# A change to a kernel

A Trainium2 kernel in raw Bass. Each change is traced through the code before it is run; then its result is given, and at the end why.

## The inputs

From the reference program:

~~~python
kernel_name = 'mk_xattn_ffn_d1_seqx_r8_7d802f'
~~~

The reference program's inputs, by name, type and shape:

~~~text
x: float32 [8, 56, 128]
ctx_768: float32 [8, 1500, 96]
L0_xattn_Wq: float32 [128, 512]
L0_xattn_Wk: float32 [96, 512]
L0_xattn_Wv: float32 [96, 512]
L0_xattn_Wout: float32 [512, 128]
L0_xattn_bout: float32 [128]
L0_ffn_clip_x: float32 [1]
L0_ffn_clip_down: float32 [1]
L0_ffn_w_gate: float32 [352, 128]
L0_ffn_w_up: float32 [352, 128]
L0_ffn_w_down: float32 [128, 352]
~~~

## The kernel

This version passes the check below. Parts that the changes do not touch are left out, as marked.

~~~python
import concourse.bass as bass
from concourse import mybir
from contextlib import ExitStack
F32 = mybir.dt.float32
F32R = mybir.dt.float32r
BF16 = mybir.dt.bfloat16
I8 = mybir.dt.int8
ACT = mybir.ActivationFunctionType
ALU = mybir.AluOpType
AX = mybir.AxisListType
B, S, D = 8, 56, 128
M, C = 1500, 96
H, DH = 8, 64
F = 352
KT = 125
T = M // KT
HQ = H * S
G = 4
GQ = HQ // G
MC = 500
NM = M // MC
CHUNKS = G * NM
PAIRS = B // 2
TOK = 2 * S
ALLTOK = B * S
LAG = 3
LO_POOL = tuple(range(0, T, 2))
LO_DVE = tuple(range(1, T, 2))
HALF_T = T // 2
THIRD_T = T // 3
FIRST_CHUNK_PLAN = (0, 0, 1, 0, 1, 2, 2, 2, 2, 2)
FULL_HEADS = 2
LOOP_QUERIES = ((4, 5), (6,), (7,))
HP = H // 2
RING = 4
SCALE = DH ** -0.5
EPS = 1e-5
QMAX = 127.0
CTX_ROWS = (slice(0, 112), slice(112, KT))
PACKED = [(g, j) for g in range(2) for j in range(3)]
HALVES = [slice(0, ALLTOK // 2), slice(ALLTOK // 2, ALLTOK)]
FT = [(0, 128), (128, 128), (256, 96)]
def chunks_at(b, t):
    if t >= T - 2:
        return [(b + 2, t - (T - 2))] if b + 2 < B else []
    if b + 1 >= B:
        return []
    if b == 0:
        return [(1, c) for c in range(sum(FIRST_CHUNK_PLAN[:t]), sum(FIRST_CHUNK_PLAN[:t + 1]))]
    if b == B - 2:
        return [(b + 1, c) for c in ((2, 3) if t == 0 else (t + 3,) if t + 3 < CHUNKS else ())]
    return [(b + 1, t + 2)]
def lo_before(n, tiles):
    return len(tiles) * (n // T) + sum(t < n % T for t in tiles)
def program(nc, x_d, ctxT_d, ctx_d, wqkT_d, wvT_d, wout_d, misc_d, wg_d, wu_d, wd_d, out_d):
    stack = ExitStack()
    with stack:
        def sb(name, shape, dt=F32):
            return stack.enter_context(nc.sbuf_tensor(name, shape, dt))
        def ps(name, cols=512, dt=F32):
            return stack.enter_context(nc.psum_tensor(name, [128, cols], dt))
        def sem(name):
            return stack.enter_context(nc.semaphore(name))
        ident = sb("ident", [128, 128])
        ident16 = sb("ident16", [128, 128], BF16)
        wqkT = sb("wqkT", [2 * DH, HP, D + C])
# ... lines 67 to 86 left out
        stats2, mv2 = sb("stats2", [TOK, 6]), sb("mv2", [TOK, 2])
        veps2, rstd2, nt2 = sb("veps2", [TOK, 1]), sb("rstd2", [TOK, 1]), sb("nt2", [TOK, 1])
        late_stats, late_mv = sb("late_stats", [TOK, 6]), sb("late_mv", [TOK, 2])
        shift2 = sb("shift2", [TOK, 1])
        late_veps, late_rstd, late_nt = sb("late_veps", [TOK, 1]), sb("late_rstd", [TOK, 1]), sb("late_nt", [TOK, 1])
        late_x, late_max = sb("late_x", [TOK, D]), sb("late_max", [TOK, 1])
        q_hi = sb("q_hi", [C + 1, B, HQ], F32R)
# ... lines 94 to 102 left out
        e_full = sb("e_full", [KT, RING, HQ])
# ... lines 104 to 130 left out
        hs = sb("hs", [128, 3])
        h8 = sb("h8", [128, 3, ALLTOK], I8)
        hq = sb("hq", [128, 3, ALLTOK], BF16)
        x1T, y = sb("x1T", [D, ALLTOK]), sb("y", [D, ALLTOK])
        warm = sb("warm", [1, 2])
        filler = sb("filler", [128, 1], BF16)
        q_full = [buf[0:C, j, TOK:ALLTOK] for buf in (silu, hh) for j in range(3)]
        p_sw = ps("p_sw", 2 * 512)
        p_m = ps("p_m", NM * 512)
        p_n = ps("p_n", NM * 512)
        p_s = [p_sw[:, 512 * i:512 * i + 512] for i in range(2)]
        p_mb = [p_m[:, 512 * i:512 * i + 512] for i in range(NM)]
        p_nb = [p_n[:, 512 * i:512 * i + 512] for i in range(NM)]
        p_o, p_x = p_nb[0:2], p_nb[2]
        q_banks = [p_s[1], p_s[0], p_mb[0], p_mb[1], p_o[1], p_mb[2], p_mb[1], p_o[1]]
        qk_banks = [p_s, p_nb[0:2], p_s, p_s]
        first_q = [bank[0:C, 2 * TOK * k:2 * TOK * (k + 1)] for bank in (p_x, p_s[1]) for k in range(2)]
        g0_banks = [p_x, p_o[1]]
        g_banks = [None, p_x, p_s[1]]
        u0_banks = [p_mb[0], p_s[0]]
        u2_banks = [p_mb[2], p_o[0]]
        u_banks = p_mb
        xh_banks = [p_o[0], p_s[1]]
        y_banks = [p_o[0], p_o[1]]
        names = """
            x0_loaded x_loaded vo_loaded misc_loaded ffn_loaded filler_made warm_made ident_made consts_made ones_made minus_made minus_copied
            ln_step ln0_step pow_made xn_made xn3_made xnT_made xnT_copied wqk_made wqk_copied wvo_made wvo_copied clip_exp clip_step
            first_q_made first_q_hi_made first_q_full_made ctxT0_hi_made ctxT0_rest_made ctxT1_hi_made first_ctxT_lo_made first_ctx_hi_made
            first_q_lo_made first_max_made xn0_made shift_made xb_made q_made q_hi_made q_full_made q_lo_made last_q_lo_made row_made ctxT_hi_made ctxT_lo_made ctx_hi_made ctx_lo_made
            max_scored chunk_max_made max_made scored exp_made lo_made lo_dve_made pv_done norm_step attn_made last_attn_made
            projected x1_made x1_kept ln2_step veps2_made pow2_made x_centred xh_made inverted inv_second inv_third late_x_made last_centred shift2_made late_projected late_kept late_step late_veps_made late_pow late_xh_made
            w_step w_quantised sig_spread wT_made wT_copied
            xhT_made x1T_made x1T_copied xmax3_step xmax_step xmax_spread xscale_made x8_made x_quantised
            gate_made up_made up2_made silu_made h_made last_h_made h_step hmax_ready hmax_spread hs_made
            h8_made h1_quantised h_quantised y_made y_step out_stored""".split()
        sems = {n: sem(n) for n in names}
        s = type("Sems", (), sems)
        qk_loaded = [sem(f"qk_loaded{k}") for k in range(3)]
# ... lines 169 to 173 left out
        block = stack.enter_context(nc.Block())
        def pair0(tile, heads):
            return tile[0:C, 0:2, heads.start * S:heads.stop * S].rearrange("p b (h i) -> p h b i", i=S)
        def by_batch(bank):
            return bank.rearrange("p (h b i) -> p h b i", b=2, i=S)
        def key_piece(k):
            return slice(k * MC, (k + 1) * MC)
        def wait_ctxT_hi(eng, b, k):
            if b == 0 and k == 0:
                eng.wait_ge(s.ctxT0_hi_made, 1)
            elif b == 0:
                eng.wait_ge(s.ctxT0_rest_made, k)
            elif b == 1:
                eng.wait_ge(s.ctxT1_hi_made, k + 1)
            else:
                eng.wait_ge(s.ctxT_hi_made, NM * (b - 2) + k + 1)
        def wait_ctxT_lo(eng, b):
            if b == 0:
                eng.wait_ge(s.first_ctxT_lo_made, NM)
            else:
                eng.wait_ge(s.ctxT_lo_made, NM * b)
        def wait_ctxT_in(eng, b):
            if b % 2:
                eng.wait_ge(ctxT_loaded[1], 16 * (b // 2 + 1))
            else:
                eng.wait_ge(ctxT_loaded[0], 16 * (b // 2))
        @block.sync
        def _(sp):
            def load_ctxT(b):
                sp.dma_start(ctxT_in[b % 2][:, :], ctxT_d[b, :, :]).then_inc(ctxT_loaded[b % 2], 16)
            def load_ctx(b):
                for rows in CTX_ROWS:
                    sp.dma_start(ctx_in[b % 2][rows, :, :].rearrange("k t c -> k (t c)"), ctx_d[b, rows, :])\
                        .then_inc(ctx_loaded[b % 2], 16)
            def move_max(b, g):
                sp.wait_ge(s.max_made, G * (b - 1) + g + 1)
                sp.dma_start(q_hi[C:C + 1, b, g * GQ:(g + 1) * GQ].bitcast(F32),
                             maxima[b % 2][:, g:g + 1]).then_inc(max_moved[b % 2], 16)
            sp.dma_start(x_in[:, 0, :], x_d[:, 0, :]).then_inc(s.x0_loaded, 16)
            for j in range(2):
                sp.dma_start(wqkT[:, j, :], wqkT_d[:, j, :]).then_inc(qk_loaded[j], 16)
            for k in range(NM):
                sp.dma_start(ctxT_in[0][:, key_piece(k)], ctxT_d[0, :, key_piece(k)]).then_inc(first_ctxT_loaded[k], 16)
            sp.dma_start(wqkT[:, 2:HP, :], wqkT_d[:, 2:HP, :]).then_inc(qk_loaded[2], 16)
            sp.wait_ge(first_ctxT_loaded[1], 16)
            load_ctxT(1)
            load_ctx(0)
            sp.wait_ge(s.minus_made, 1)
            for p in range(1, 3):
                sp.dma_start(ctxT_hi[p][C:C + 1, :].bitcast(F32), ctxT_hi[0][C:C + 1, :].bitcast(F32)).then_inc(s.minus_copied, 16)
            for g in range(G - 2):
                sp.wait_ge(s.first_max_made, g + 1)
                sp.dma_start(q_hi[C:C + 1, 0, g * GQ:(g + 1) * GQ].bitcast(F32), maxima[0][:, g:g + 1])\
                    .then_inc(max_moved[0], 16)
            wait_ctxT_lo(sp, 0)
            load_ctx(1)
            load_ctxT(2)
            sp.dma_start(wvT[:, :, :], wvT_d).then_inc(s.vo_loaded, 16)
            sp.dma_start(wout[:, :, :], wout_d).then_inc(s.vo_loaded, 16)
            sp.dma_start(misc[:, :], misc_d).then_inc(s.misc_loaded, 16)
            sp.dma_start(wg[:, 0:2, :], wg_d[0:256, :].rearrange("(t p) h -> p t h", p=128)).then_inc(s.ffn_loaded, 16)
            sp.dma_start(wg[0:96, 2, :], wg_d[256:F, :]).then_inc(s.ffn_loaded, 16)
            sp.dma_start(wu[:, 0:2, :], wu_d[0:256, :].rearrange("(t p) h -> p t h", p=128)).then_inc(s.ffn_loaded, 16)
            sp.dma_start(wu[0:96, 2, :], wu_d[256:F, :]).then_inc(s.ffn_loaded, 16)
            sp.dma_start(wd[:, :], wd_d).then_inc(s.ffn_loaded, 16)
            for b in range(B - 1):
                for g in range(G):
                    move_max(b + 1, g)
                if b + 2 < B:
                    sp.wait_ge(s.ctx_lo_made, 3 * (b + 1))
                    load_ctx(b + 2)
                if b + 3 < B:
                    wait_ctxT_lo(sp, b + 1)
                    load_ctxT(b + 3)
            sp.wait_ge(s.y_step, 2)
            sp.dma_start(out_d[:, HALVES[0]], y[:, HALVES[0]]).then_inc(s.out_stored, 16)
            sp.wait_ge(s.out_stored, 32)
        @block.gpsimd
        def _(pool):
# ... lines 253 to 270 left out
            pool.wait_ge(s.pow_made, 2)
            three = slice(1, PAIRS)
            pool.tensor_tensor(nt[:, three], rstd[:, three], rstd[:, three], ALU.mult).then_inc(s.pow_made, 1)
            pool.wait_ge(s.pow_made, 3)
            pool.tensor_tensor(nt[:, three], nt[:, three], veps[:, three], ALU.mult).then_inc(s.pow_made, 1)
            pool.wait_ge(s.pow_made, 4)
            pool.tensor_scalar(nt[:, three], nt[:, three], 3.0, None, ALU.subtract).then_inc(s.pow_made, 1)
            pool.wait_ge(s.pow_made, 5)
            pool.tensor_tensor(rstd[:, three], nt[:, three], rstd[:, three], ALU.mult).then_inc(s.pow_made, 1)
            pool.wait_ge(s.pow_made, 6)
            pool.tensor_tensor(nt[:, three], minus_mean[:, three], rstd[:, three], ALU.mult).then_inc(s.shift_made, 1)
            pool.wait_ge(s.shift_made, 1)
            pool.tensor_scalar(xn[:, 3, :], x_in[:, 3, :], mv[:, 3, 0:1], rstd[:, 3:4], ALU.subtract, ALU.mult).then_inc(s.xn3_made, 1)
            pool.wait_ge(s.ctxT0_hi_made, 1)
            pool.wait_ge(s.ctxT0_rest_made, 2)
            for k in range(NM):
                pool.tensor_tensor(ctxT_lo[0][:, key_piece(k)], ctxT_in[0][:, key_piece(k)], ctxT_hi[0][0:C, key_piece(k)],
                                   ALU.subtract).then_inc(s.first_ctxT_lo_made, 1)
            pool.wait_ge(s.first_q_full_made, 3)
            def split_first_q_lo(b):
                pool.tensor_tensor(q_lo[:, b, :], e_full[0:C, b, :], q_hi[0:C, b, :], ALU.subtract)\
                    .then_inc(s.first_q_lo_made, 1)
                pool.wait_ge(s.first_q_lo_made, b + 1)
            split_first_q_lo(0)
            pool.wait_ge(ctx_loaded[0], 32)
            pool.tensor_copy(ctx_hi[0][:, :, 0:C], ctx_in[0][:, :, :]).then_inc(s.first_ctx_hi_made, 1)
            pool.wait_ge(s.first_ctx_hi_made, 1)
            def split_q_lo(h):
                pool.wait_ge(s.q_full_made, h + 1)
                pool.tensor_tensor(q_lo[:, 2:B, h * S:(h + 1) * S],
                                   q_full[h].rearrange("p (b i) -> p b i", i=S),
                                   q_hi[0:C, 2:B, h * S:(h + 1) * S], ALU.subtract).then_inc(s.q_lo_made, 1)
                pool.wait_ge(s.q_lo_made, h + 1)
            def split_ctxT_lo(b, k):
                wait_ctxT_hi(pool, b, k)
                if k == 0 and b >= 2:
                    pool.wait_ge(s.scored, T * (b - 1))
                pool.tensor_tensor(ctxT_lo[b % 2][:, key_piece(k)], ctxT_in[b % 2][:, key_piece(k)],
                                   ctxT_hi[b % 3][0:C, key_piece(k)], ALU.subtract).then_inc(s.ctxT_lo_made, 1)
                pool.wait_ge(s.ctxT_lo_made, NM * (b - 1) + k + 1)
            def split_ctx_lo(b, k):
                if b:
                    pool.wait_ge(s.ctx_hi_made, 2 * (b - 1) + (1 if k == 0 else 2))
                if k == 0 and b >= 2:
                    pool.wait_ge(s.pv_done, T * (b - 1))
                tiles = slice(k * THIRD_T, (k + 1) * THIRD_T)
                pool.tensor_tensor(ctx_lo[b % 2][:, tiles, :], ctx_in[b % 2][:, tiles, :], ctx_hi[b % 2][:, tiles, 0:C],
                                   ALU.subtract).then_inc(s.ctx_lo_made, 1)
                pool.wait_ge(s.ctx_lo_made, 3 * b + k + 1)
# ... lines 320 to 375 left out
            pool.tensor_scalar(late_nt[:, :], late_rstd[:, :], late_rstd[:, :], late_veps[:, :], ALU.mult, ALU.mult)\
                .then_inc(s.late_pow, 1)
            pool.wait_ge(s.veps2_made, PAIRS - 1)
            pool.tensor_tensor(rstd2[:, :], veps2[:, :], minus_half[:, 0:1], ALU.pow).then_inc(s.pow2_made, 1)
            pool.wait_ge(s.silu_made, 3)
            pool.wait_ge(s.up2_made, 1)
            pool.tensor_tensor(hh[0:96, 2, HALVES[1]], silu[0:96, 2, HALVES[1]], up2[:, HALVES[1]], ALU.mult)\
                .then_inc(s.last_h_made, 1)
        @block.scalar
        def _(act):
            act.wait_ge(s.warm_made, 1)
            act.activation(warm[:, :], warm[:, :], ACT.Exp)
            act.dma_start(x_in[:, 1:PAIRS, :], x_d[:, 1:PAIRS, :]).then_inc(s.x_loaded, 16)
            def copy_wqk(j, banks):
                act.wait_ge(s.wqk_made, j + 1)
                act.activation(wqk[:, :, j, :], banks[:, 0:1024].rearrange("d (k c) -> d k c", k=2)[:, :, 0:C], ACT.Copy)\
                    .then_inc(s.wqk_copied, 1)
            def split_first_q(g):
                act.wait_ge(s.first_q_made, g + 1)
                heads = slice(2 * g, 2 * g + 2)
                act.activation(pair0(q_hi, heads), by_batch(first_q[g]), ACT.Copy).then_inc(s.first_q_hi_made, 1)
                act.activation(pair0(e_full, heads), by_batch(first_q[g]), ACT.Copy).then_inc(s.first_q_full_made, 1)
            copy_wqk(0, p_sw)
            act.wait_ge(s.xnT_made, 1)
            act.activation(xnT[:, 0:TOK], p_mb[2][:, 0:TOK], ACT.Copy, scale=-0.5).then_inc(s.xnT_copied, 1)
            split_first_q(0)
            copy_wqk(1, p_n)
            def normalised(p):
                act.activation(xn[:, p, :], x_in[:, p, :], ACT.Identity, bias=nt[:, p:p + 1], scale=rstd[:, p:p + 1])\
                    .then_inc(s.xn_made, 1)
            split_first_q(1)
            act.wait_ge(s.wqk_made, 3)
            act.activation(wqk[:, :, 2:HP, :].rearrange("d k j c -> d k (j c)"),
                           p_sw[:, 0:1024].rearrange("d (k c) -> d k c", k=2)[:, :, 0:2 * C], ACT.Copy).then_inc(s.wqk_copied, 1)
            act.wait_ge(s.shift_made, 1)
            normalised(1)
            normalised(2)
            act.wait_ge(s.first_q_made, G)
            for g in range(2, G):
                act.activation(pair0(q_hi, slice(2 * g, 2 * g + 2)), by_batch(first_q[g]), ACT.Copy).then_inc(s.first_q_hi_made, 1)
            act.wait_ge(s.xnT_made, 2)
            act.activation(xnT[:, TOK:ALLTOK], p_s[0][:, 0:ALLTOK - TOK], ACT.Copy, scale=-0.5).then_inc(s.xnT_copied, 1)
            act.activation(pair0(e_full, slice(4, H)), by_batch(p_s[1][0:C, 0:HQ]), ACT.Copy).then_inc(s.first_q_full_made, 1)
            def row_copy():
                act.wait_ge(s.row_made, 1)
                act.activation(q_hi[C:C + 1, 0, 2 * GQ:HQ], p_mb[2][C:C + 1, 2 * GQ:HQ], ACT.Copy).then_inc(max_moved[0], 32)
            def split_q(h):
                q_psum = q_banks[h][0:C, TOK:ALLTOK]
                act.wait_ge(s.q_made, h + 1)
                act.activation(q_hi[0:C, 2:B, h * S:(h + 1) * S], q_psum.rearrange("p (b i) -> p b i", i=S), ACT.Copy)\
                    .then_inc(s.q_hi_made, 1)
                if h < FULL_HEADS:
                    act.activation(q_full[h], q_psum, ACT.Copy).then_inc(s.q_full_made, 1)
            def ctxT1_hi(k):
                if k == 0:
                    wait_ctxT_in(act, 1)
                act.activation(ctxT_hi[1][0:C, key_piece(k)], ctxT_in[1][:, key_piece(k)], ACT.Copy)\
                    .then_inc(s.ctxT1_hi_made, 1)
            ctxT1_hi(0)
# ... lines 435 to 439 left out
            def split_ctxT_hi(b, k):
                if k == 0:
                    wait_ctxT_in(act, b)
                    if b >= 3:
                        act.wait_ge(s.scored, T * (b - 2))
                act.activation(ctxT_hi[b % 3][0:C, key_piece(k)], ctxT_in[b % 2][:, key_piece(k)], ACT.Copy)\
                    .then_inc(s.ctxT_hi_made, 1)
            def split_ctx_hi(b, k):
                if k == 0:
                    act.wait_ge(ctx_loaded[b % 2], 32 * (b // 2 + 1))
                    if b >= 2:
                        act.wait_ge(s.pv_done, T * (b - 1))
                tiles = slice(k * HALF_T, (k + 1) * HALF_T)
                act.activation(ctx_hi[b % 2][:, tiles, 0:C], ctx_in[b % 2][:, tiles, :], ACT.Copy)\
                    .then_inc(s.ctx_hi_made, 1)
            for n in range(T * B):
# ... lines 456 to 460 left out
                if b == 2 and t in (1, 2, 5):
                    j = t // 2
                    act.activation(wvo[C:128, :, j, :], wvo[32 * j:32 * j + 32, :, 3, :], ACT.Copy).then_inc(s.wvo_copied, 1)
                if b == 1 and t == 2:
                    act.wait_ge(s.misc_loaded, 16)
# ... lines 466 to 474 left out
                else:
                    if b == 1 and t == 11:
                        act.wait_ge(s.wvo_made, 1)
                        for par, bank in enumerate((p_o[0], p_x)):
                            act.activation(wvo[0:C, :, par::2, :], bank[0:C, 0:HP * D].rearrange("p (g j c) -> p g j c", g=2, c=D),
                                           ACT.Copy).then_inc(s.wvo_copied, 1)
                    if n == LO_DVE[0]:
                        act.wait_ge(s.first_max_made, G)
# ... lines 483 to 499 left out
            for k in range(2):
                blocks = slice(k * (HQ // 64), (k + 1) * (HQ // 64))
                act.wait_ge(s.inverted, k + 1)
                act.activation(inv_t[32:64, blocks], inv_t[0:32, blocks], ACT.Copy).then_inc(s.inv_second, 1)
            act.wait_ge(s.late_projected, 1)
            act.activation(x1[:, PAIRS - 2, :], p_o[0][0:TOK, 0:D], ACT.Copy).then_inc(s.late_kept, 1)
            act.activation(warm[:, :], sig127[0:1, :], ACT.Silu)
            act.wait_ge(s.shift2_made, 1)
            act.activation(x1_now[:, :], p_x[0:TOK, 0:D], ACT.Identity, bias=shift2[:, :], scale=0.5)\
                .then_inc(s.last_centred, 1)
            for k, dst in enumerate((wgT[:, :], wuT[:, :], wdT[:, :, :])):
                src = p_mb[k].bitcast(BF16)
                if k == 2:
                    act.wait_ge(s.late_x_made, 1)
                    act.wait_ge(s.late_pow, 3)
                    act.activation(xh[:, PAIRS - 2, :], late_x[:, :], ACT.Copy, scale=late_rstd[:, :]).then_inc(s.late_xh_made, 1)
                act.wait_ge(s.wT_made, k + 1)
                if k < 2:
                    act.activation(dst, src[:, 0:F], ACT.Copy).then_inc(s.wT_copied, 1)
                else:
                    act.activation(dst[:, 0:2, :], src[:, 0:2 * D].rearrange("p (f n) -> p f n", n=D), ACT.Copy)
                    act.activation(dst[0:96, 2, :], src[0:96, 2 * D:3 * D], ACT.Copy).then_inc(s.wT_copied, 1)
            act.wait_ge(s.x1T_made, 1)
            act.activation(x1T[:, :], p_s[0][:, 0:ALLTOK], ACT.Copy).then_inc(s.x1T_copied, 1)
            act.wait_ge(s.xmax_step, 5)
            others = HALVES[1]
            act.activation(x8[:, others], xh_banks[1][:, others], ACT.Copy, scale=xs[:, 2:3]).then_inc(s.x8_made, 1)
            act.wait_ge(s.xscale_made, 1)
            for k, cols in enumerate(HALVES):
# ... lines 529 to 540 left out
            act.wait_ge(s.hs_made, 1)
            act.activation(h8[:, 1, :], hh[:, 1, 0:ALLTOK], ACT.Copy, scale=hs[:, 2:3]).then_inc(s.h8_made, 1)
            act.wait_ge(s.h8_made, 1)
            for cols in HALVES:
                act.activation(hq[:, 1, cols], h8[:, 1, cols], ACT.Copy).then_inc(s.h1_quantised, 1)
            act.wait_ge(s.y_step, 3)
            act.dma_start(out_d[:, HALVES[1]], y[:, HALVES[1]]).then_inc(s.out_stored, 16)
        @block.vector
        def _(dve):
# ... lines 550 to 557 left out
            dve.wait_ge(s.ln0_step, 2)
            dve.tensor_scalar(veps[:, 0:1], mv[:, 0, 1:2], EPS, None, ALU.add).then_inc(s.ln0_step, 1)
            dve.wait_ge(s.x_loaded, 16)
            for p in range(1, PAIRS):
# ... lines 562 to 578 left out
            dve.tensor_scalar(minus_mean[:, 1:PAIRS], mv[:, 1:PAIRS, 0], -1.0, None, ALU.mult)
            dve.tensor_scalar(veps[:, 1:PAIRS], mv[:, 1:PAIRS, 1], EPS, None, ALU.add).then_inc(s.ln_step, 1)
            dve.wait_ge(first_ctxT_loaded[0], 16)
            dve.tensor_copy(ctxT_hi[0][0:C, key_piece(0)], ctxT_in[0][:, key_piece(0)]).then_inc(s.ctxT0_hi_made, 1)
# ... lines 583 to 585 left out
            def first_max(g):
                dve.wait_ge(s.max_scored, NM * (g + 1))
                banks = (p_m, p_n)[g % 2][0:GQ, :].rearrange("p (k c) -> p k c", k=NM)
                dve.reduce_max(maxima[0][:, g:g + 1], banks[:, :, 0:MC], AX.XY).then_inc(s.first_max_made, 1)
            def split_q_lo(h):
                dve.wait_ge(s.q_hi_made, h + 1)
                heads_q = slice(h * S, (h + 1) * S)
                dve.tensor_tensor(q_lo[:, 2:B, heads_q],
                                  q_banks[h][0:C, TOK:ALLTOK].rearrange("p (b i) -> p b i", i=S),
                                  q_hi[0:C, 2:B, heads_q], ALU.subtract).then_inc(s.last_q_lo_made, 1)
            def chunk(b, c):
                dve.wait_ge(s.max_scored, CHUNKS * b + c + 1)
                dve.reduce_max(chunk_max[:, c // NM, c % NM:c % NM + 1], p_mb[c % NM][0:GQ, 0:MC], AX.X)\
                    .then_inc(s.chunk_max_made, 1)
            def group(b, g):
                dve.wait_ge(s.chunk_max_made, CHUNKS * (b - 1) + NM * g + NM)
                dve.reduce_max(maxima[b % 2][:, g:g + 1], chunk_max[:, g, :], AX.X).then_inc(s.max_made, 1)
            for g in range(G):
                first_max(g)
            def e_lo_from_psum(n):
                k = n % RING
                dve.wait_ge(s.exp_made, 2 * n + 2)
                dve.tensor_tensor(e_lo[:, k, :], p_x[0:KT, 0:HQ], e_hi[:, k, :], ALU.subtract).then_inc(s.lo_dve_made, 1)
            def normalise(b, par, step):
                done = 5 * b
                if step == 0:
                    dve.wait_ge(s.pv_done, T * b + T)
                    dve.transpose(den_t[:, :], p_o[par][C:128, 0:HQ]).then_inc(s.norm_step, 1)
                elif step == 1:
                    dve.wait_ge(s.norm_step, done + 1)
# ... lines 616 to 641 left out
                def columns(k, cols, blocks, heads):
                    dve.transpose(den_t[:, cols], p_o[1][C:128, cols]).then_inc(step[k], 1)
                def invert(k, cols, blocks, heads):
                    dve.wait_ge(step[k], 1)
                    dve.reciprocal(inv_t[0:32, blocks], den_t[:, cols].rearrange("p (k j) -> p k j", j=32)[:, :, 0])\
                        .then_inc(s.inverted, 1)
                def rows(k, cols, blocks, heads):
                    dve.wait_ge(s.inverted, k + 1)
                    dve.wait_ge(s.inv_second, k + 1)
                    dve.wait_ge(s.inv_third, k + 1)
                    dve.transpose(inv[:, cols], inv_t[:, blocks].unsqueeze(2).to_broadcast([C, n_blocks, 32]))\
                        .then_inc(step[k], 1)
                def scale(first, n_heads):
                    cols = slice(first * S, (first + n_heads) * S)
                    dve.tensor_tensor(attn[0:C, first // 4, first % 4:first % 4 + n_heads, 1, :],
                                      p_o[1][0:C, cols].rearrange("p (h i) -> p h i", i=S),
                                      inv[:, cols].rearrange("p (h i) -> p h i", i=S), ALU.mult)\
                        .then_inc(s.last_attn_made, 1)
# ... lines 660 to 672 left out
            def residual(p, step):
# ... lines 674 to 683 left out
                elif step == 2:
                    dve.wait_ge(s.ln2_step, 2 * p + 1)
                    dve.tensor_scalar(x1[:, p, :], x1_now[:, :], 1.0, None, ALU.mult).then_inc(s.x1_kept, 1)
                    dve.bn_aggr(mv2[:, :], stats2[:, :]).then_inc(s.ln2_step, 1)
                else:
                    dve.wait_ge(s.ln2_step, 2 * p + 2)
                    dve.tensor_scalar(veps2[:, :], mv2[:, 1:2], EPS, None, ALU.add).then_inc(s.veps2_made, 1)
            def layernorm2(p):
                dve.tensor_scalar(x1_now[:, :], x1_now[:, :], mv2[:, 0:1], None, ALU.subtract)\
                    .then_inc(s.x_centred, 1)
                dve.wait_ge(s.pow2_made, 4 * p + 4)
                dve.wait_ge(s.x_centred, p + 1)
                dve.tensor_scalar(xh[:, p, :], x1_now[:, :], rstd2[:, :], -0.5, ALU.mult, ALU.mult).then_inc(s.xh_made, 1)
# ... lines 697 to 699 left out
            def quantise_weights(step):
                if step == 0:
                    dve.wait_ge(s.ffn_loaded, 80)
                    for k, w in ((0, wg), (3, wu)):
                        dve.reduce_max(wmax[:, k:k + 2], w[:, 0:2, :], AX.X, apply_absolute_value=True)
                        dve.reduce_max(wmax[0:96, k + 2:k + 3], w[0:96, 2, :], AX.X, apply_absolute_value=True)
                    dve.reduce_max(wmax[:, 6:7], wd[:, :], AX.X, apply_absolute_value=True).then_inc(s.w_step, 1)
                elif step == 1:
                    dve.wait_ge(s.w_step, 2)
                    dve.tensor_scalar(wscale[:, :], wmax[:, :], 1.0 / QMAX, None, ALU.mult).then_inc(s.w_step, 1)
                    dve.wait_ge(s.w_step, 3)
                    dve.reciprocal(winv[:, :], wscale[:, :]).then_inc(s.w_step, 1)
                elif step < 4:
                    dve.wait_ge(s.w_step, 4)
                    for w, q, r, cols in (jobs[0:3], jobs[3:])[step - 2]:
                        dve.tensor_scalar(w8[0:w.shape[0], cols], w, r, None, ALU.mult).then_inc(s.w_step, 1)
                else:
                    for n in (range(4), range(4, 7))[step - 4]:
# ... lines 718 to 720 left out
            for b in range(B):
# ... lines 722 to 724 left out
                for t in range(T):
# ... lines 726 to 755 left out
                    if b == B - 1 and t == 6:
                        dve.reduce_max(xmax[:, 0:2], xh[:, 0:2, :], AX.X, apply_absolute_value=True).then_inc(s.xmax3_step, 1)
                    if b == B - 1 and t == 8:
                        dve.wait_ge(s.xmax3_step, 1)
                        dve.reduce_max(xmax[:, 3:4], xmax[:, 0:2], AX.X).then_inc(s.xmax3_step, 1)
                    if b == B - 1 and t == 9:
                        dve.wait_ge(s.xmax3_step, 2)
                        dve.tensor_scalar(xmax[:, 2:3], xmax[:, 3:4], -1.0, None, ALU.mult).then_inc(s.xmax_step, 1)
            e_lo_from_psum(T * B - 1)
            normalise_last()
            late = PAIRS - 2
            dve.wait_ge(s.late_kept, 1)
            dve.bn_stats(late_stats[:, :], x1[:, late, :]).then_inc(s.late_step, 1)
            dve.wait_ge(s.late_step, 1)
            dve.bn_aggr(late_mv[:, :], late_stats[:, :]).then_inc(s.late_step, 1)
            dve.wait_ge(s.late_step, 2)
            dve.tensor_scalar(late_veps[:, :], late_mv[:, 1:2], EPS, None, ALU.add).then_inc(s.late_veps_made, 1)
            dve.tensor_scalar(late_x[:, :], x1[:, late, :], late_mv[:, 0:1], -0.5, ALU.subtract, ALU.mult)\
                .then_inc(s.late_x_made, 1)
            dve.wait_ge(s.projected, PAIRS - 1)
            dve.bn_stats(stats2[:, :], p_x[0:TOK, 0:D]).then_inc(s.ln2_step, 1)
            dve.wait_ge(s.ln2_step, 2 * PAIRS - 3)
            dve.bn_aggr(mv2[:, :], stats2[:, :]).then_inc(s.ln2_step, 1)
            dve.wait_ge(s.ln2_step, 2 * PAIRS - 2)
            dve.tensor_scalar(veps2[:, :], mv2[:, 1:2], EPS, None, ALU.add).then_inc(s.veps2_made, 1)
            dve.tensor_scalar(shift2[:, :], mv2[:, 0:1], -0.5, None, ALU.mult).then_inc(s.shift2_made, 1)
            dve.wait_ge(s.late_x_made, 1)
            dve.reduce_max(late_max[:, :], late_x[:, :], AX.X, apply_absolute_value=True).then_inc(s.late_step, 1)
            dve.wait_ge(s.late_pow, 2)
            dve.scalar_tensor_tensor(late_rstd[:, :], late_nt[:, :], 3.0, late_rstd[:, :], ALU.subtract, ALU.mult)\
                .then_inc(s.late_pow, 1)
            dve.wait_ge(s.last_centred, 1)
            dve.reduce_max(xmax1[:, :], x1_now[:, :], AX.X, apply_absolute_value=True).then_inc(s.xmax_step, 1)
            dve.wait_ge(s.xmax_step, 1)
            dve.wait_ge(s.late_pow, 3)
            dve.wait_ge(s.late_step, 3)
            dve.scalar_tensor_tensor(xmax[:, 2:3], late_max[:, :], late_rstd[:, :], xmax[:, 2:3], ALU.mult, ALU.min)\
                .then_inc(s.late_step, 1)
            dve.wait_ge(s.pow2_made, 4 * (PAIRS - 2) + 1)
            newton_one(dve, rstd2[:, :], nt2[:, :], veps2[:, :], s.ln2_step, 2 * (PAIRS - 1))
            dve.wait_ge(s.xmax_step, 2)
            dve.wait_ge(s.late_step, 4)
            dve.scalar_tensor_tensor(xmax[:, 3:4], xmax1[:, :], rstd2[:, :], xmax[:, 2:3], ALU.mult, ALU.min)\
                .then_inc(s.xmax_step, 1)
            dve.tensor_scalar(xh[:, PAIRS - 1, :], x1_now[:, :], rstd2[:, :], -1.0, ALU.mult, ALU.mult)\
                .then_inc(s.xh_made, 1)
            dve.tensor_copy(x1[:, PAIRS - 1, :], p_x[0:TOK, 0:D]).then_inc(s.x1_kept, 1)
            dve.wait_ge(s.xmax_spread, 1)
            dve.reduce_max(xs[:, 1:2], p_mb[0][:, 0:TOK], AX.X).then_inc(s.xmax_step, 1)
            dve.wait_ge(s.xmax_step, 4)
            dve.reciprocal(xs[:, 2:3], xs[:, 1:2]).then_inc(s.xmax_step, 1)
            own, others = HALVES
            dve.wait_ge(s.xmax_step, 5)
            dve.wait_ge(s.xhT_made, 1)
            dve.tensor_scalar(x8[:, own], xh_banks[0][:, own], xs[:, 2:3], None, ALU.mult).then_inc(s.xmax_step, 1)
            dve.wait_ge(s.xmax_step, 6)
            dve.tensor_copy(xq[:, own], x8[:, own]).then_inc(s.x_quantised, 1)
            dve.tensor_scalar(xscale[:, :], wscale[:, 0:6], xs[:, 1:2], None, ALU.mult).then_inc(s.xscale_made, 1)
            dve.wait_ge(s.x8_made, 1)
            dve.tensor_copy(xq[:, others], x8[:, others]).then_inc(s.x_quantised, 1)
            def multiply(f, bank, cols, n_silu, n_up):
                fn = FT[f][1]
                dve.wait_ge(s.up_made, n_up)
                dve.wait_ge(s.silu_made, n_silu)
                dve.scalar_tensor_tensor(hh[0:fn, f, cols], bank[0:fn, cols], xscale[0:fn, 3 + f:4 + f],
                                         silu[0:fn, f, cols], ALU.mult, ALU.mult).then_inc(s.h_made, 1)
            for k, cols in enumerate(HALVES):
                multiply(0, u0_banks[k], cols, k + 1, k + 1)
            multiply(2, u2_banks[0], own, 3, 3)
            dve.wait_ge(s.h_made, 2)
            dve.reduce_max(h_flat[:, 3 * ALLTOK:3 * ALLTOK + 1], hh[:, 0, :], AX.X, apply_absolute_value=True).then_inc(s.h_step, 1)
            multiply(1, u_banks[1], slice(0, ALLTOK), 4, 4)
            dve.wait_ge(s.h_made, 4)
            dve.wait_ge(s.last_h_made, 1)
            dve.wait_ge(s.h_step, 1)
            dve.reduce_max(hmax1[:, :], h_flat[:, ALLTOK:3 * ALLTOK + 1], AX.X, apply_absolute_value=True)\
                .then_inc(s.hmax_ready, 1)
            dve.wait_ge(s.hmax_spread, 1)
            dve.reduce_max(hs[:, 1:2], p_o[0][:, 0:128], AX.X).then_inc(s.h_step, 1)
            dve.wait_ge(s.h_step, 2)
            dve.reciprocal(hs[:, 2:3], hs[:, 1:2]).then_inc(s.hs_made, 1)
            dve.wait_ge(s.hs_made, 1)
            for f in (0, 2):
                fn = FT[f][1]
                dve.tensor_scalar(h8[0:fn, f, :], hh[0:fn, f, 0:ALLTOK], hs[0:fn, 2:3], None, ALU.mult).then_inc(s.h_step, 1)
            dve.wait_ge(s.h_step, 3)
            dve.tensor_copy(hq[:, 0, :], h8[:, 0, :]).then_inc(s.h_quantised, 1)
            dve.wait_ge(s.h_step, 4)
            for cols in HALVES:
                dve.tensor_copy(hq[0:96, 2, cols], h8[0:96, 2, cols]).then_inc(s.h_quantised, 1)
            dve.tensor_tensor(hs[:, 0:1], hs[:, 1:2], wscale[:, 6:7], ALU.mult).then_inc(s.y_step, 1)
            dve.wait_ge(s.y_step, 1)
            for k, cols in enumerate(HALVES):
                dve.wait_ge(s.y_made, k + 1)
                dve.scalar_tensor_tensor(y[:, cols], y_banks[k][:, 0:ALLTOK // 2], hs[:, 0:1], x1T[:, cols],
                                         ALU.mult, ALU.add).then_inc(s.y_step, 1)
        @block.tensor
        def _(pe):
            def busy(n, bank, cols=512):
                for _ in range(n):
                    pe.matmul(bank[:, 0:cols], filler[:, :].to_broadcast([128, 128]),
                              filler[:, :].to_broadcast([128, cols]), start=True, stop=True)
            pe.wait_ge(s.filler_made, 1)
            busy(7, p_x)
            def weights_qk(j):
                if j < HP - 1:
                    pe.wait_ge(qk_loaded[j], 16)
                if j == 2:
                    pe.wait_ge(s.wqk_copied, 1)
                at = C if j == HP - 1 else 0
                for k in range(2):
                    rows = slice(k * DH, (k + 1) * DH)
                    last = pe.matmul(qk_banks[j][k][:, at:at + C], wqkT[rows, j, 0:D], wqkT[rows, j, D:D + C], start=True, stop=True)
                return last
# ... lines 870 to 874 left out
            busy(5, p_x, 128)
            def first_max_chunks(g):
                pe.wait_ge(s.first_q_hi_made, g + 1)
                if g >= 2:
                    pe.wait_ge(s.first_max_made, g - 1)
                for k in range(NM):
                    if g == 1 and k == 2:
                        pe.wait_ge(s.first_q_full_made, 2)
                    if g == 0:
                        wait_ctxT_hi(pe, 0, k)
                    pe.matmul((p_mb, p_nb)[g % 2][k][0:GQ, 0:MC], q_hi[0:C, 0, g * GQ:(g + 1) * GQ],
                              ctxT_hi[0][0:C, key_piece(k)], start=True, stop=True).then_inc(s.max_scored, 1)
# ... lines 887 to 912 left out
            def scores_hi(n):
                b, t = divmod(n, T)
                if t == 0:
                    pe.wait_ge(max_moved[b % 2], 16 * G * (b // 2 + 1))
                pe.matmul(p_s[n % 2][0:KT, 0:HQ], ctxT_hi[b % 3][:, t * KT:(t + 1) * KT], q_hi[:, b, :], start=False, stop=True)\
                    .then_inc(s.scored, 1)
# ... lines 919 to 943 left out
            def project(p):
                pe.wait_ge(s.attn_made, 2 * p + 2)
                if p == 0:
                    pe.wait_ge(s.wvo_copied, 5)
                for n, (g, j) in enumerate(PACKED):
                    last = pe.matmul(p_o[1][0:TOK, 0:D], attn[:, g, j, :, :].rearrange("c b i -> c (b i)"), wvo[:, g, j, :],
                                     start=(n == 0), stop=(n == 5))
                last.then_inc(s.projected, 1)
            def project_late(p):
                pe.wait_ge(s.attn_made, B - 1)
                pe.matmul(p_o[0][0:TOK, 0:D], ident[0:TOK, 0:TOK], xb[:, p, :], start=True, stop=False)
                for n, (g, j) in enumerate(PACKED):
                    last = pe.matmul(p_o[0][0:TOK, 0:D], attn_late[:, g, j, :, :].rearrange("c b i -> c (b i)"),
                                     wvo[:, g, j, :], start=False, stop=(n == 5))
                last.then_inc(s.late_projected, 1)
            def project_last(p):
                pe.wait_ge(s.lo_dve_made, len(LO_DVE) * B)
                pe.wait_ge(s.x1_made, PAIRS - 2)
                pe.matmul(p_x[0:TOK, 0:D], ident[0:TOK, 0:TOK], xb[:, p, :], start=True, stop=False)
                for h in range(H):
                    pe.wait_ge(s.last_attn_made, 1 + h // 2)
                    last = pe.matmul(p_x[0:TOK, 0:D], attn[0:C, h // 4, h % 4, :, :].rearrange("c b i -> c (b i)"),
                                     wvo[0:C, h // 4, h % 4, :], start=False, stop=(h == H - 1))
                last.then_inc(s.projected, 1)
            def weights_vo():
                pe.wait_ge(s.vo_loaded, 32)
                pe.wait_ge(s.attn_made, 1)
                pe.wait_ge(s.lo_dve_made, lo_before(T + 11, LO_DVE))
                for j in range(HP):
                    for k, bank in enumerate((p_o[0], p_x)):
                        rows = slice(k * DH, (k + 1) * DH)
                        last = pe.matmul(bank[0:C, j * D:(j + 1) * D], wvT[rows, j, :], wout[rows, j, :],
                                         start=True, stop=True)
                last.then_inc(s.wvo_made, 1)
            def transpose_weights(k):
                o = p_mb[k].bitcast(BF16)
                for f, (f0, fn) in enumerate(FT):
                    if k < 2:
                        last = pe.transpose(o[:, f0:f0 + fn], (wg_q, wu_q)[k][0:fn, f, :], ident16[0:fn, 0:fn])
                    else:
                        last = pe.transpose(o[0:fn, f * D:(f + 1) * D], wd_q[:, f0:f0 + fn], ident16[:, :])
                last.then_inc(s.wT_made, 1)
            def query(h):
                if h == 0:
                    pe.wait_ge(s.first_q_full_made, 3)
                elif h == 1:
                    pe.wait_ge(s.xnT_copied, 2)
                elif h < 4:
                    pe.wait_ge(s.first_max_made, G - 1)
                elif h == 4:
                    pe.wait_ge(s.first_max_made, G)
                elif h >= 6:
                    pe.wait_ge(s.last_q_lo_made, h - 4)
                pe.matmul(q_banks[h][0:C, TOK:ALLTOK], wqk[:, h % 2, h // 2, :], xnT[:, TOK:ALLTOK], start=True, stop=True)\
                    .then_inc(s.q_made, 1)
            def row(g):
                return pe.matmul(p_mb[2][C:C + 1, g * GQ:(g + 1) * GQ], maxima[0][:, g:g + 1], ident[0:GQ, 0:GQ],
                                 start=True, stop=True)
            def first_queries(g):
                for k in range(2):
                    last = pe.matmul(first_q[g][:, k * TOK:(k + 1) * TOK], wqk[:, k, g, :], xnT[:, 0:TOK], start=True, stop=True)
                last.then_inc(s.first_q_made, 1)
            pe.wait_ge(s.wqk_copied, 1)
            pe.wait_ge(s.xnT_copied, 1)
            first_queries(0)
            weights_qk(1).then_inc(s.wqk_made, 1)
            busy(2, p_s[0], 128)
            first_max_chunks(0)
            pe.wait_ge(s.wqk_copied, 2)
            pe.wait_ge(s.first_q_full_made, 1)
            first_queries(1)
            weights_qk(2)
            weights_qk(3).then_inc(s.wqk_made, 1)
            first_max_chunks(1)
            pe.wait_ge(s.wqk_copied, 3)
            first_queries(2)
            first_queries(3)
            pe.wait_ge(s.xn_made, 2)
            pe.wait_ge(s.xn3_made, 1)
            for p in range(1, PAIRS):
                last = pe.transpose(p_s[0][:, (p - 1) * TOK:p * TOK], xn[:, p, :], ident[0:TOK, 0:TOK])
            last.then_inc(s.xnT_made, 1)
            first_max_chunks(2)
            first_max_chunks(3)
            pe.wait_ge(s.xnT_copied, 2)
            query(0)
            query(1)
            query(2)
            pe.wait_ge(s.first_max_made, G - 1)
            row(2)
            pe.wait_ge(s.first_max_made, G)
            row(3).then_inc(s.row_made, 1)
            query(3)
            pe.wait_ge(s.ones_made, 2)
            pe.wait_ge(s.minus_made, 1)
# ... lines 1039 to 1092 left out
            def gate(f):
                f0, fn = FT[f]
                pe.matmul(g_banks[f][0:fn, 0:ALLTOK], wgT[:, f0:f0 + fn], xq[:, :], start=True, stop=True)\
                    .then_inc(s.gate_made, 1)
# ... lines 1097 to 1102 left out
            for k in (1, 0):
                last = pe.matmul(u2_banks[k][0:96, HALVES[k]], wuT[:, 256:F], xq[:, HALVES[k]], start=True, stop=True)
            last.then_inc(s.up_made, 1)
            pe.wait_ge(s.silu_made, 1)
            gate(1)
            pe.matmul(u_banks[1][:, 0:ALLTOK], wuT[:, 128:256], xq[:, :], start=True, stop=True).then_inc(s.up_made, 1)
            pe.wait_ge(s.silu_made, 2)
            busy(11, p_o[1])
            pe.wait_ge(s.hmax_ready, 1)
            pe.matmul(p_o[0][:, 0:128], hmax1[:, 0:1].to_broadcast([128, 128]), ident_sig[1][:, :],
                      start=True, stop=True).then_inc(s.hmax_spread, 1)
            busy(7, p_o[1])
            pe.wait_ge(s.h_quantised, 1)
            for k, cols in enumerate(HALVES):
                pe.matmul(y_banks[k][:, 0:ALLTOK // 2], wdT[:, 0, :], hq[:, 0, cols], start=True, stop=False)
            for k, cols in enumerate(HALVES):
                pe.wait_ge(s.h1_quantised, k + 1)
                pe.matmul(y_banks[k][:, 0:ALLTOK // 2], wdT[:, 1, :], hq[:, 1, cols], start=False, stop=False)
                pe.wait_ge(s.h_quantised, k + 2)
                pe.matmul(y_banks[k][:, 0:ALLTOK // 2], wdT[0:96, 2, :], hq[0:96, 2, cols], start=False, stop=True)\
                    .then_inc(s.y_made, 1)
def newton_one(dve, r, t, v, step, n):
    dve.scalar_tensor_tensor(t, r, r, v, ALU.mult, ALU.mult).then_inc(step, 1)
    dve.wait_ge(step, n + 1)
    dve.scalar_tensor_tensor(r, t, 3.0, r, ALU.subtract, ALU.mult).then_inc(step, 1)
    dve.wait_ge(step, n + 2)
def kernel(x, ctx_768, L0_xattn_Wq, L0_xattn_Wk, L0_xattn_Wv, L0_xattn_Wout, L0_xattn_bout,
           L0_ffn_clip_x, L0_ffn_clip_down, L0_ffn_w_gate, L0_ffn_w_up, L0_ffn_w_down):
    import numpy as np
    from concourse import bacc
    from concourse.bass_utils import run_bass_kernel_spmd
# ... lines 1134 to 1151 left out
    args = [nc.dram_tensor(k, v.shape, mybir.dt.from_np(v.dtype), kind="ExternalInput").ap() for k, v in arrays.items()]
    out = nc.dram_tensor("out_d", (D, ALLTOK), F32, kind="ExternalOutput").ap()
# ... lines 1154 to 1158 left out
~~~

## The check

Each version is built for the chip and then run in the instruction-level simulator with its race detector on. The run must end, and the outputs must be finite and agree with the reference within bounds. A version can fail by a data race, a semaphore race, a deadlock, NaN or inf, wrong values, a read of memory that it has not written, or a refusal by the build. The simulator fills memory that was never written with NaN and refuses most reads of bytes that still belong to an earlier tile. The race detector takes semaphore waits and drains, with what follows from them, as order. Queue order serves between TensorE's matmuls and transposes, except in the row-tile case below; on another engine it does not order a compute instruction's write after an earlier compute instruction's read, whatever the distance. It also counts as data races, when nothing orders them, two engines on one PSUM bank and 32-partition quadrant, reads included; two matmuls from different row tiles of one tiling mode into one bank and quadrant; and two Pool instructions in which different Q7 cores both read or both write the same 16 partitions, the cores being counted from each operand's start partition. A wait on an engine's compute instruction covers its earlier compute instructions. Most reads of SBUF or PSUM bytes last written under another tensor's name are refused, padding included.

## Change 1, to the kernel above

~~~diff
--- before.py
+++ after.py
@@ -144,7 +144,7 @@
         p_o, p_x = p_nb[0:2], p_nb[2]
         q_banks = [p_s[1], p_s[0], p_mb[0], p_mb[1], p_o[1], p_mb[2], p_mb[1], p_o[1]]
         qk_banks = [p_s, p_nb[0:2], p_s, p_s]
-        first_q = [bank[0:C, 2 * TOK * k:2 * TOK * (k + 1)] for bank in (p_x, p_s[1]) for k in range(2)]
+        first_q = [bank[0:C, 2 * TOK * k:2 * TOK * (k + 1)] for bank, k in ((p_x, 0), (p_x, 1), (p_s[0], 0), (p_s[1], 0))]
         g0_banks = [p_x, p_o[1]]
         g_banks = [None, p_x, p_s[1]]
         u0_banks = [p_mb[0], p_s[0]]
@@ -210,8 +210,7 @@
                 sp.dma_start(q_hi[C:C + 1, b, g * GQ:(g + 1) * GQ].bitcast(F32),
                              maxima[b % 2][:, g:g + 1]).then_inc(max_moved[b % 2], 16)
             sp.dma_start(x_in[:, 0, :], x_d[:, 0, :]).then_inc(s.x0_loaded, 16)
-            for j in range(2):
-                sp.dma_start(wqkT[:, j, :], wqkT_d[:, j, :]).then_inc(qk_loaded[j], 16)
+            sp.dma_start(wqkT[:, 0, :], wqkT_d[:, 0, :]).then_inc(qk_loaded[0], 16)
             for k in range(NM):
                 sp.dma_start(ctxT_in[0][:, key_piece(k)], ctxT_d[0, :, key_piece(k)]).then_inc(first_ctxT_loaded[k], 16)
             sp.dma_start(wqkT[:, 2:HP, :], wqkT_d[:, 2:HP, :]).then_inc(qk_loaded[2], 16)
@@ -286,7 +285,7 @@
             for k in range(NM):
                 pool.tensor_tensor(ctxT_lo[0][:, key_piece(k)], ctxT_in[0][:, key_piece(k)], ctxT_hi[0][0:C, key_piece(k)],
                                    ALU.subtract).then_inc(s.first_ctxT_lo_made, 1)
-            pool.wait_ge(s.first_q_full_made, 3)
+            pool.wait_ge(s.first_q_full_made, G)
             def split_first_q_lo(b):
                 pool.tensor_tensor(q_lo[:, b, :], e_full[0:C, b, :], q_hi[0:C, b, :], ALU.subtract)\
                     .then_inc(s.first_q_lo_made, 1)
@@ -385,6 +384,7 @@
         def _(act):
             act.wait_ge(s.warm_made, 1)
             act.activation(warm[:, :], warm[:, :], ACT.Exp)
+            act.dma_start(wqkT[:, 1, :], wqkT_d[:, 1, :]).then_inc(qk_loaded[1], 16)
             act.dma_start(x_in[:, 1:PAIRS, :], x_d[:, 1:PAIRS, :]).then_inc(s.x_loaded, 16)
             def copy_wqk(j, banks):
                 act.wait_ge(s.wqk_made, j + 1)
@@ -408,14 +408,11 @@
             act.activation(wqk[:, :, 2:HP, :].rearrange("d k j c -> d k (j c)"),
                            p_sw[:, 0:1024].rearrange("d (k c) -> d k c", k=2)[:, :, 0:2 * C], ACT.Copy).then_inc(s.wqk_copied, 1)
             act.wait_ge(s.shift_made, 1)
-            normalised(1)
-            normalised(2)
-            act.wait_ge(s.first_q_made, G)
             for g in range(2, G):
-                act.activation(pair0(q_hi, slice(2 * g, 2 * g + 2)), by_batch(first_q[g]), ACT.Copy).then_inc(s.first_q_hi_made, 1)
+                normalised(g - 1)
+                split_first_q(g)
             act.wait_ge(s.xnT_made, 2)
             act.activation(xnT[:, TOK:ALLTOK], p_s[0][:, 0:ALLTOK - TOK], ACT.Copy, scale=-0.5).then_inc(s.xnT_copied, 1)
-            act.activation(pair0(e_full, slice(4, H)), by_batch(p_s[1][0:C, 0:HQ]), ACT.Copy).then_inc(s.first_q_full_made, 1)
             def row_copy():
                 act.wait_ge(s.row_made, 1)
                 act.activation(q_hi[C:C + 1, 0, 2 * GQ:HQ], p_mb[2][C:C + 1, 2 * GQ:HQ], ACT.Copy).then_inc(max_moved[0], 32)
@@ -772,15 +769,15 @@
             dve.tensor_scalar(late_veps[:, :], late_mv[:, 1:2], EPS, None, ALU.add).then_inc(s.late_veps_made, 1)
             dve.tensor_scalar(late_x[:, :], x1[:, late, :], late_mv[:, 0:1], -0.5, ALU.subtract, ALU.mult)\
                 .then_inc(s.late_x_made, 1)
+            dve.wait_ge(s.late_x_made, 1)
+            dve.reduce_max(late_max[:, :], late_x[:, :], AX.X, apply_absolute_value=True).then_inc(s.late_step, 1)
             dve.wait_ge(s.projected, PAIRS - 1)
             dve.bn_stats(stats2[:, :], p_x[0:TOK, 0:D]).then_inc(s.ln2_step, 1)
             dve.wait_ge(s.ln2_step, 2 * PAIRS - 3)
             dve.bn_aggr(mv2[:, :], stats2[:, :]).then_inc(s.ln2_step, 1)
             dve.wait_ge(s.ln2_step, 2 * PAIRS - 2)
+            dve.tensor_scalar(shift2[:, :], mv2[:, 0:1], -0.5, None, ALU.mult).then_inc(s.shift2_made, 1)
             dve.tensor_scalar(veps2[:, :], mv2[:, 1:2], EPS, None, ALU.add).then_inc(s.veps2_made, 1)
-            dve.tensor_scalar(shift2[:, :], mv2[:, 0:1], -0.5, None, ALU.mult).then_inc(s.shift2_made, 1)
-            dve.wait_ge(s.late_x_made, 1)
-            dve.reduce_max(late_max[:, :], late_x[:, :], AX.X, apply_absolute_value=True).then_inc(s.late_step, 1)
             dve.wait_ge(s.late_pow, 2)
             dve.scalar_tensor_tensor(late_rstd[:, :], late_nt[:, :], 3.0, late_rstd[:, :], ALU.subtract, ALU.mult)\
                 .then_inc(s.late_pow, 1)
@@ -838,11 +835,11 @@
             for f in (0, 2):
                 fn = FT[f][1]
                 dve.tensor_scalar(h8[0:fn, f, :], hh[0:fn, f, 0:ALLTOK], hs[0:fn, 2:3], None, ALU.mult).then_inc(s.h_step, 1)
-            dve.wait_ge(s.h_step, 3)
-            dve.tensor_copy(hq[:, 0, :], h8[:, 0, :]).then_inc(s.h_quantised, 1)
             dve.wait_ge(s.h_step, 4)
             for cols in HALVES:
-                dve.tensor_copy(hq[0:96, 2, cols], h8[0:96, 2, cols]).then_inc(s.h_quantised, 1)
+                for f in (0, 2):
+                    fn = FT[f][1]
+                    dve.tensor_copy(hq[0:fn, f, cols], h8[0:fn, f, cols]).then_inc(s.h_quantised, 1)
             dve.tensor_tensor(hs[:, 0:1], hs[:, 1:2], wscale[:, 6:7], ALU.mult).then_inc(s.y_step, 1)
             dve.wait_ge(s.y_step, 1)
             for k, cols in enumerate(HALVES):
@@ -985,7 +982,7 @@
                 last.then_inc(s.wT_made, 1)
             def query(h):
                 if h == 0:
-                    pe.wait_ge(s.first_q_full_made, 3)
+                    pe.wait_ge(s.first_q_full_made, G)
                 elif h == 1:
                     pe.wait_ge(s.xnT_copied, 2)
                 elif h < 4:
@@ -1018,12 +1015,13 @@
             pe.wait_ge(s.wqk_copied, 3)
             first_queries(2)
             first_queries(3)
+            first_max_chunks(2)
+            pe.wait_ge(s.first_q_full_made, 3)
             pe.wait_ge(s.xn_made, 2)
             pe.wait_ge(s.xn3_made, 1)
             for p in range(1, PAIRS):
                 last = pe.transpose(p_s[0][:, (p - 1) * TOK:p * TOK], xn[:, p, :], ident[0:TOK, 0:TOK])
             last.then_inc(s.xnT_made, 1)
-            first_max_chunks(2)
             first_max_chunks(3)
             pe.wait_ge(s.xnT_copied, 2)
             query(0)
@@ -1112,13 +1110,12 @@
             pe.matmul(p_o[0][:, 0:128], hmax1[:, 0:1].to_broadcast([128, 128]), ident_sig[1][:, :],
                       start=True, stop=True).then_inc(s.hmax_spread, 1)
             busy(7, p_o[1])
-            pe.wait_ge(s.h_quantised, 1)
             for k, cols in enumerate(HALVES):
+                pe.wait_ge(s.h_quantised, 2 * k + 1)
                 pe.matmul(y_banks[k][:, 0:ALLTOK // 2], wdT[:, 0, :], hq[:, 0, cols], start=True, stop=False)
-            for k, cols in enumerate(HALVES):
                 pe.wait_ge(s.h1_quantised, k + 1)
                 pe.matmul(y_banks[k][:, 0:ALLTOK // 2], wdT[:, 1, :], hq[:, 1, cols], start=False, stop=False)
-                pe.wait_ge(s.h_quantised, k + 2)
+                pe.wait_ge(s.h_quantised, 2 * k + 2)
                 pe.matmul(y_banks[k][:, 0:ALLTOK // 2], wdT[0:96, 2, :], hq[0:96, 2, cols], start=False, stop=True)\
                     .then_inc(s.y_made, 1)
 def newton_one(dve, r, t, v, step, n):
~~~

### Trace

1. The hunks in order.
 - `first_q`: group 2 moves from `p_s[1][0:96, 0:224]` to `p_s[0][0:96, 0:224]`. Group 3 moves from `p_s[1]` columns 224:448 to columns 0:224.
 - SP: the load of `wqkT[:, 1, :]` leaves this queue.
 - Pool: the wait on `first_q_full_made` goes from 3 to G = 4.
 - ACT: the `wqkT[:, 1, :]` load arrives, with `qk_loaded[1]`.
 - ACT: `normalised(1)`, `split_first_q(2)`, `normalised(2)`, `split_first_q(3)` are interleaved, and the joint `e_full` copy goes.
 - DVE tail: the `late_max` reduction moves up, and `shift2` goes before `veps2`.
 - DVE: the `hq` copies for f = 0 and 2 are split by half and interleaved.
 - PE: `query(0)` waits for G. `first_max_chunks(2)` goes before the xn transposes, which gain a wait on `first_q_full_made` 3.
 - PE: the y matmuls are regrouped per half, with new counts on `h_quantised`.

2. Shapes of `first_q`. 2 * TOK = 224 = 2 heads * 2 batches * 56, so `by_batch(first_q[2])` gives [96, 2, 2, 56]. `pair0(q_hi, slice(4, 6))` gives columns 224:336 for two batches in the same order. PE writes `first_q[g][:, k * TOK:(k + 1) * TOK]`, which is 0:112 and 112:224 and fits each slice. `e_full` has RING = 4 slots and at least 96 partitions, so `pair0(e_full, slice(6, 8))` is inside it. The four groups cover the columns 0:112, 112:224, 224:336 and 336:448 of both batches.

3. Does `first_queries(2)` overwrite `p_s[0]` while something reads it? `weights_qk(2)` and `weights_qk(3)` wrote columns 0:192 of both `p_s` banks, and ACT reads them in the copy that raises `wqk_copied` to 3. PE runs `pe.wait_ge(s.wqk_copied, 3)` before `first_queries(2)` and `first_queries(3)`. The earlier `busy(2, p_s[0], 128)` is PE itself. Closed by that wait.

4. Bank conflicts between PE and ACT. ACT reads `p_s[0]` for g = 2 after `first_q_made` reaches 3. PE may then be writing `first_q[3]`, which is now in `p_s[1]`, another bank. The Trainium skill's PSUM page says that engines on different banks run clean. ACT reads `p_s[1]` only after `first_q_made` 4, and PE's next write to `p_s[1]` is `query(0)` (columns 112:448), which waits for `first_q_full_made` 4. Both ACT reads of group 3 are covered by the fourth increment.

5. The transposes write `p_s[0][:, 0:336]` while group 2 may still be live there. The added `pe.wait_ge(s.first_q_full_made, 3)` stands before them. ACT's third increment is the `e_full` copy of group 2, and the `q_hi` copy of group 2 is the ACT instruction before it. Both reads are covered. `query(1)` next writes `p_s[0]` behind `xnT_copied` 2.

6. `first_max_chunks(2)` now runs earlier. It waits for `first_q_hi_made` 3 and `first_max_made` 1, then writes `p_mb[0..2]` for partitions 0:112. The readers of these banks were DVE's `first_max(0)`, covered by `first_max_made` 1, and ACT's xnT copy out of `p_mb[2]`, which PE awaited with `xnT_copied` 1. The next writes in `p_mb` are `query(2)` and `query(3)`, which wait for `first_max_made` 3, and the rows. `max_scored` still rises 3, 6, 9, 12 in group order. `first_max_chunks(3)` waits for `first_q_hi_made` 4 and `first_max_made` 2 before it touches `p_nb`. No overlap is left.

7. Could the new order deadlock? ACT after `shift_made`: `normalised(1)`, wait `first_q_made` 3, two copies, `normalised(2)`, wait `first_q_made` 4, two copies, wait `xnT_made` 2. PE issues `first_queries(2)` and `first_queries(3)` with only `wqk_copied` 3 needed, so both ACT waits are met. PE then needs hi 3, full 3, `xn_made` 2 and `xn3_made` 1. The first three come from ACT without the transposes. `xn3_made` comes from Pool before Pool's wait on `first_q_full_made`. `first_max_made` 1 needs only group 0 scores. There is no cycle among printed waits.

8. Pool's `split_first_q_lo(0)` reads `e_full[0:C, 0, :]` and `q_hi[0:C, 0, :]`, all 448 columns. ACT's increments of `first_q_full_made` now number exactly four, one per `split_first_q`. Count 4 covers every hi and full copy. The `first_q_full_made` 2 wait inside `first_max_chunks(1)` keeps its meaning: groups 0 and 1 out of `p_x`.

9. The moved DMA. `wqkT[:, 1, :]` is written once, now from ACT's queue. `weights_qk(1)` waits on `qk_loaded[1]` 16, and that semaphore has this one DMA only. It touches bytes disjoint from SP's loads of j = 0 and 2:4. A plain copy is legal from ACT. `act.wait_ge(s.warm_made, 1)` before it needs nothing of `wqkT`.

10. DVE tail, `late_max`. `late_step` goes 1 (bn_stats), 2 (bn_aggr), 3 (`late_max`), 4 (the `xmax` combine), as before. The moved reduction sits behind `late_x_made` 1, so `late_x` has landed. The combine waits for `late_step` 3. The `late_rstd` product still waits for `late_pow` 2. Nothing in the reduction uses what `projected` guards.

11. `shift2` before `veps2`. Both read `mv2` after `ln2_step` 6 (four from pairs 0 and 1, then 5 and 6). Did somebody rely on `shift2_made` to cover `veps2`? ACT uses only `shift2` and `p_x` after it. Pool's reader waits for `veps2_made` 3, and DVE's `newton_one` waits for `pow2_made` 9, which Pool raises after that wait, so the chain holds. ACT may now read `p_x` while DVE forms `veps2`, which is SBUF to SBUF. DVE's `p_x` read in bn_stats was awaited through `ln2_step`, and its next `p_x` read lies behind `last_centred`. `x1_now` is written by ACT after older DVE uses, which come before `shift2` on DVE.

12. The `hq` copies. `h_step` is 1, 2, then 3 and 4 from the two h8 scalings, and the wait for 4 covers both. Copies raise `h_quantised`: half 0 f = 0 gives 1, half 0 f = 2 gives 2, half 1 gives 3 and 4. PE waits 2k + 1 = 1, 3 before `hq[:, 0, cols]` and 2k + 2 = 2, 4 before `hq[0:96, 2, cols]`. The ACT part keeps `h1_quantised` k + 1. All three parts match.

13. y banks. The first matmul writes `p_o[0]`, which DVE read for `hs[:, 1:2]`. `h_quantised` 1 is a later DVE instruction, so that read is ordered. Group k = 0 closes with `stop=True` and `y_made` 1. DVE may read `p_o[0]` while PE accumulates in `p_o[1]`, another bank. Each group begins with `start=True` in its own bank, so no has_written bits are cleared across groups. The `busy(7, p_o[1])` writes are PE before PE.

14. Omitted bodies (kernel, max_chunk, normalise, normalise_last, quantise_weights, residual, scores_lo, weighted) are left out, and nothing is assumed from them. The changed semaphores with new totals are `first_q_full_made` (3 to 4) and `h_quantised` (3 to 4), and the printed waits on both agree.

15. Weighing. No fault was found. The riskiest new access is the transposes into `p_s[0]` over the group 2 queries, and `pe.wait_ge(s.first_q_full_made, 3)` closes it. Next is the halved `hq` handoff, closed by the 2k + 1 and 2k + 2 counts. The values are the same arithmetic as before. The forecast is that the version passes.

Verdict before the run: it passes the check (chance of passing: 93 in 100).

### Result

The version passed the check. It also gave the right result on a Trainium2 chip.

## Why change 1 passed

A near version failed with a data race:

~~~text
PsumBankConflict: PSUM bank conflict (core 0): Activation READ(p_sw) and the earlier PE WRITE(p_sw) both use PSUM bank 1, partitions 0-31, and nothing orders them: the earlier instruction is PE instruction #40 and engine Activation is only synchronized with PE instructions through #38.
Prior Instruction I-1834 :  PE Matmult out=[dt.float32@p_sw_set+848:[[1024, 96], [1, 112]]] in=[dt.float32@xnT_set:[[448, 128], [1, 112]], dt.float32@wqk_set+672:[[768, 128], [1, 96]]] start_tensor_calc=True stop_tensor_calc=True tile_size=(128, 128) tile_position=(0, 0)  update:S[first_q_made]++1
[cut]
~~~

From that version to this one:

~~~diff
--- before.py
+++ after.py
@@ -145,5 +145,5 @@
         q_banks = [p_s[1], p_s[0], p_mb[0], p_mb[1], p_o[1], p_mb[2], p_mb[1], p_o[1]]
         qk_banks = [p_s, p_nb[0:2], p_s, p_s]
-        first_q = [bank[0:C, 2 * TOK * k:2 * TOK * (k + 1)] for bank in (p_x, p_s[1]) for k in range(2)]
+        first_q = [bank[0:C, 2 * TOK * k:2 * TOK * (k + 1)] for bank, k in ((p_x, 0), (p_x, 1), (p_s[0], 0), (p_s[1], 0))]
         g0_banks = [p_x, p_o[1]]
         g_banks = [None, p_x, p_s[1]]
@@ -286,5 +286,5 @@
                 pool.tensor_tensor(ctxT_lo[0][:, key_piece(k)], ctxT_in[0][:, key_piece(k)], ctxT_hi[0][0:C, key_piece(k)],
                                    ALU.subtract).then_inc(s.first_ctxT_lo_made, 1)
-            pool.wait_ge(s.first_q_full_made, 3)
+            pool.wait_ge(s.first_q_full_made, G)
             def split_first_q_lo(b):
                 pool.tensor_tensor(q_lo[:, b, :], e_full[0:C, b, :], q_hi[0:C, b, :], ALU.subtract)\
@@ -411,9 +411,7 @@
             for g in range(2, G):
                 normalised(g - 1)
-                act.wait_ge(s.first_q_made, g + 1)
-                act.activation(pair0(q_hi, slice(2 * g, 2 * g + 2)), by_batch(first_q[g]), ACT.Copy).then_inc(s.first_q_hi_made, 1)
+                split_first_q(g)
             act.wait_ge(s.xnT_made, 2)
             act.activation(xnT[:, TOK:ALLTOK], p_s[0][:, 0:ALLTOK - TOK], ACT.Copy, scale=-0.5).then_inc(s.xnT_copied, 1)
-            act.activation(pair0(e_full, slice(4, H)), by_batch(p_s[1][0:C, 0:HQ]), ACT.Copy).then_inc(s.first_q_full_made, 1)
             def row_copy():
                 act.wait_ge(s.row_made, 1)
@@ -985,5 +983,5 @@
             def query(h):
                 if h == 0:
-                    pe.wait_ge(s.first_q_full_made, 3)
+                    pe.wait_ge(s.first_q_full_made, G)
                 elif h == 1:
                     pe.wait_ge(s.xnT_copied, 2)
@@ -1019,4 +1017,5 @@
             first_queries(3)
             first_max_chunks(2)
+            pe.wait_ge(s.first_q_full_made, 3)
             pe.wait_ge(s.xn_made, 2)
             pe.wait_ge(s.xn3_made, 1)
~~~

The easiest place to break was ACT copying query group 2 out of PSUM while PE writes group 3. ACT's `split_first_q(g)` waits only for `first_q_made` g + 1, so for g = 2 it starts at 3. PE issues `first_queries(3)` straight after `first_queries(2)`. The new `first_q` list keeps this right: group 2 lies in `p_s[0]`, group 3 in `p_s[1]`.

The near version kept both groups in `p_s[1]` but had already replaced the single wait on G by `act.wait_ge(s.first_q_made, g + 1)`. The PE write in its message starts at element 848 = 512 + 336, and 336 = 224 + 112, so it is the second matmul of group 3. Its weights offset 672 = 384 + 3 * 96 agrees. ACT was synchronised through #38, two matmuls earlier, the end of group 2. The ACT instruction is not named; likely it is the `q_hi` copy of group 2. In the passing kernel before the change, `act.wait_ge(s.first_q_made, G)` protected the shared bank.

The deciding rule, in the message and the Trainium skill's PSUM page, is per bank and quadrant: disjoint columns do not help. Reusing `p_s[0]` for the transposes is then covered by `pe.wait_ge(s.first_q_full_made, 3)`; dropping that line was not run.

The trace in hindsight. The forecast was right. Step 4 decided it: at `first_q_made` 3 ACT reads `p_s[0]` while PE may write `p_s[1]`. Recounted: `first_q_full_made` reaches 4, `h_quantised` goes 1 to 4, `late_step` 1 to 4, and `pow2_made` is awaited at 9. Step 11's "four from pairs 0 and 1" rests partly on the left-out lines of `residual`, though the printed waits 2 * PAIRS - 3 = 5 and 2 * PAIRS - 2 = 6 fit it. Step 15 put the transposes first; the near run points at the group 2 and 3 overlap of step 4. The pass settles the simulator's view of the moved `late_max` and the `h_quantised` order, and the separate chip run gave the right result.

To carry over. When one wait for all producers is split into a wait per group, check whether the next group's matmul writes the PSUM bank and quadrant that the other engine is still reading; separate columns of one bank are not enough.
